# A change to a kernel

A Trainium2 kernel in raw Bass. Each change is traced through the code before it is run; then its result is given, and at the end why.

## The inputs

From the reference program:

~~~python
kernel_name = 'mk_adj_resnorm_d2_adj_r2_df4b3c'
_drawn_inputs = setup_inputs
def setup_inputs(seed: int=0):
    np.random.seed(seed)
    _w = jnp.asarray
    def _rec_inputs():
        import jax
        import jax.numpy as jnp
        _gk = jax.random.key(seed)
        x = -0.0002928 + 1 * jax.random.normal(jax.random.fold_in(_gk, 1), (4096, 256), jnp.float32)
        _a = jax.random.bernoulli(jax.random.fold_in(_gk, 2), 0.00195312, (4096, 4096))
        adj = _a.astype(jnp.int32)
        return (x, adj)
    x, adj = _rec_inputs()
    def _L0_gnn_setup():
        import jax, jax.numpy as jnp
        import numpy as np
        EPS = 1e-08
        key = jax.random.key(seed)
        k1, k2, k3 = jax.random.split(key, 3)
        N, IN_DIM, OUT_DIM = (4096, 256, 256)
        h = jax.random.normal(k1, (N, IN_DIM), dtype=jnp.float32)
        adj = jax.random.randint(k2, (N, N), 0, 2, dtype=jnp.int32)
        W = jax.random.normal(k3, (OUT_DIM, IN_DIM), dtype=jnp.float32) * (1.0 / np.sqrt(IN_DIM))
        return {'h': h, 'adj': adj, 'W': W}
    _L0_gnn_all = _L0_gnn_setup()
    _L0_gnn_in = {k: v for k, v in _L0_gnn_all.items() if k in ('W',)}
    del _L0_gnn_all
    def _L1_gnn_setup():
        import jax, jax.numpy as jnp
        import numpy as np
        N, D_IN, D_OUT = (4096, 256, 256)
        key = jax.random.key(seed)
        ks = jax.random.split(key, 8)
        scale_in = 1.0 / np.sqrt(D_IN)
        scale_cat = 1.0 / np.sqrt(2 * D_OUT)
        return {'x': jax.random.normal(ks[0], (N, D_IN), dtype=jnp.float32), 'adj': jax.random.randint(ks[1], (N, N), 0, 2, dtype=jnp.int32), 'W_self': jax.random.uniform(ks[2], (D_IN, D_OUT), jnp.float32, -scale_in, scale_in), 'b_self': jax.random.uniform(ks[3], (D_OUT,), jnp.float32, -scale_in, scale_in), 'W_nb': jax.random.uniform(ks[4], (D_IN, D_OUT), jnp.float32, -scale_in, scale_in), 'b_nb': jax.random.uniform(ks[5], (D_OUT,), jnp.float32, -scale_in, scale_in), 'W_comb': jax.random.uniform(ks[6], (2 * D_OUT, D_OUT), jnp.float32, -scale_cat, scale_cat), 'b_comb': jax.random.uniform(ks[7], (D_OUT,), jnp.float32, -scale_cat, scale_cat)}
    _L1_gnn_all = _L1_gnn_setup()
    _L1_gnn_in = {k: v for k, v in _L1_gnn_all.items() if k in ('W_self', 'b_self', 'W_nb', 'b_nb', 'W_comb', 'b_comb')}
    del _L1_gnn_all
    return {'x': x, 'adj': adj, 'L0_gnn_W': _L0_gnn_in['W'], 'L1_gnn_W_self': _L1_gnn_in['W_self'], 'L1_gnn_b_self': _L1_gnn_in['b_self'], 'L1_gnn_W_nb': _L1_gnn_in['W_nb'], 'L1_gnn_b_nb': _L1_gnn_in['b_nb'], 'L1_gnn_W_comb': _L1_gnn_in['W_comb'], 'L1_gnn_b_comb': _L1_gnn_in['b_comb']}
def setup_inputs(seed=0):
    import zlib
    import numpy as np
    out = dict(_drawn_inputs(seed))
    spreads = {}
    factors = {'L1_gnn_b_self': 6.224, 'L1_gnn_b_nb': 5.27, 'L1_gnn_b_comb': 3.169}
    for name, (base, spread) in spreads.items():
        noise = np.random.default_rng([zlib.crc32(name.encode()), seed]).standard_normal(out[name].shape)
        drawn = base * np.exp(spread * noise) if base else spread * noise
        out[name] = jnp.asarray(drawn.astype(out[name].dtype))
    for name, factor in factors.items():
        out[name] = (out[name] * factor).astype(out[name].dtype)
    return out
~~~

## The kernel

This version passes the check below. Parts that the changes do not touch are left out, as marked.

~~~python
import concourse.bass as bass
from concourse import mybir
from contextlib import ExitStack
import math
N, D, P = 4096, 256, 128
KD = D // P
NT = N // P
SUB = 4
SW = SUB * P
NS = N // SW
BITS = 8
NC = NT // BITS
UNITS = BITS // 2
UPS = NC * UNITS
QUARTER = N // 4
VW = 2 * D + 2
LOW = D + 2
EPS_SIM = 1e-8
EPS_LN = 1e-5
SIM_SCALE = 1024.0
VAL_TOP = 8192.0
X1_SCALE = 2048.0
MASK_ONE = 2.0
EXP_BIAS = -1.0 + 13.0 * math.log(2.0)
def gnn_kernel(nc, x, adj, w0, w_self, b_self, w_nb, b_nb, w_comb, b_comb, out):
    f32, f16, bf16 = mybir.dt.float32, mybir.dt.float16, mybir.dt.bfloat16
    u16, u8, i32 = mybir.dt.uint16, mybir.dt.uint8, mybir.dt.int32
    ALU, ACT, AX = mybir.AluOpType, mybir.ActivationFunctionType, mybir.AxisListType
    ds = bass.ds
    ctx = ExitStack()
    with ctx:
        def sb(name, shape, dt):
            return ctx.enter_context(nc.sbuf_tensor(name, shape, dt))
        def sem(name):
            return ctx.enter_context(nc.semaphore(name))
        X = sb("X", [P, NT, D], f32)
# ... lines 37 to 43 left out
        exps_split = sb("exps_split", [P, 2, 2, SUB, 2, P], f16)
# ... lines 45 to 81 left out
        bcomb_in = wst[:, 6, :]
        bcast = wstT[:, 6:8, :].rearrange("p a (b n) -> p (a b) n", n=P)
        mask_flat = mask[:, :, :].rearrange("p b w -> p (b w)")
        xT = mask_flat[:, 0:4 * SW].bitcast(f32).rearrange("p (t k n) -> p t k n", t=SUB, k=KD)
        unit = mask_flat[:, 4 * SW:8 * SW].bitcast(f16).rearrange("p (h t d) -> p h t d", h=2, t=SUB)
        mask16 = mask_flat.bitcast(f16).rearrange("p (b w) -> p b w", w=SW)
        mask_pairs = mask_flat.bitcast(f16).rearrange("p (q w) -> p q w", w=2 * SW)
        x1s = values
        Xc = X[:, :, :].rearrange("p (b c) d -> p c b d", c=NC)
        x1c = x1s[:, :, :].rearrange("p (b c) d -> p c b d", c=NC)
        late = similar[:, :, :, :].rearrange("p h k n -> p (h k n)").bitcast(f32)
        aggT = late[:, 0:1024].rearrange("p (k n) -> p k n", k=KD)
        x1T = late[:, 1024:2048].rearrange("p (t k n) -> p t k n", t=SUB, k=KD)
        feat = late[:, 2048:3072].rearrange("p (t d) -> p t d", d=D)
        result = late[:, 3072:4096].rearrange("p (t d) -> p t d", d=D)
        ps = ctx.enter_context(nc.psum_tensor("ps", [P, 8, 512], f32))
        ps_flat = ps[:, :, :].rearrange("p b w -> p (b w)")
        sim_ps = [ps_flat[:, 0:1024], ps_flat[:, 1024:2048]]
        word_ps = sim_ps[1].bitcast(bf16)
        out_ps = ps[:, 4:8, :]
        kept = nc.dram_tensor("kept_exps", (NS, NC, NS, P, SUB, 2, P), f16, kind="Internal").ap()
        x_first, x_rest, w_in, wc_in = sem("x_first"), sem("x_rest"), sem("w_in"), sem("wc_in")
        w0_ready = sem("w0_ready")
        consts, staged, ln_done = sem("consts"), sem("staged"), sem("layernorm_done")
        pool_step = sem("pool_step")
        w_t, w_tc = sem("w_transposed"), sem("w_copied")
        bc_done, fused, fused_copied = sem("bias_columns"), sem("weights_fused"), sem("fused_copied")
        xt_done, xt_copied = sem("x_transposed"), sem("x_copied")
        wh_done, wh_copied, sq_done = sem("wh_done"), sem("wh_copied"), sem("squares_done")
        n2_done, rn_done = sem("norm2_done"), sem("rnorm_done")
        unit_hi, unit_done = sem("unit_high"), sem("unit_done")
        ut_done, ut_copied = sem("unit_transposed"), sem("unit_copied")
        top_done, max_done, all_max, scale_done, vscale_done = (
            sem("row_max_done"), sem("max_done"), sem("all_max"), sem("scale_done"), sem("vscale_done"))
        vh_done, vl_done = sem("values_high"), sem("values_low")
        adj_ready = [sem("adj_ready0"), sem("adj_ready1")]
        bits_done, deg_done = sem("bits_done"), sem("deg_done")
        pairs_done, sums_done = sem("pairs_done"), sem("sums_done")
        kept_done = {b: sem(f"kept_done{b}") for b in range(1, NS)}
        mirror_ready = {b: sem(f"mirror_ready{b}") for b in range(NS - 1)}
        words_t, words_stored = sem("words_transposed"), sem("words_stored")
        unpacked, diag_done = sem("unpacked"), sem("diag_done")
        sims, exps, highs, lows, masked, attended = (
            sem("sims"), sem("exps"), sem("highs"), sem("lows"), sem("masked"), sem("attended"))
        rs_done, rs_scaled, attn_read = sem("rsum_done"), sem("rsum_scaled"), sem("attn_read")
        st_done, parts_done, var_done, rstd_done = (
            sem("stats_done"), sem("moment_parts"), sem("variance_done"), sem("rstd_done"))
        deg_sum, deg_max, rdeg_done = sem("deg_sum"), sem("deg_max"), sem("rdeg_done")
        x1_hi, x1_split = sem("x1_high"), sem("x1_split")
        mask_ready, mask_used = sem("mask_ready"), sem("mask_used")
        agg_copied = sem("agg_copied")
        x1t_done, x1t_copied = sem("x1_transposed"), sem("x1t_copied")
        feat_done, feat_b, feat_sum, feat_res = (
            sem("features_done"), sem("features_biased"), sem("features_summed"), sem("features_residual"))
        stored = sem("stored")
        block = ctx.enter_context(nc.Block())
        def since(eng, s, v):
            if not (isinstance(v, int) and v <= 0):
                eng.wait_ge(s, v)
        def pair_of(k):
            return UNITS - 1 - k % UNITS
        def computed(s, k):
            return [kk for kk in range(2) if 2 * pair_of(k) + kk >= s]
        def mirrored(s, k):
            return [kk for kk in range(2) if 2 * pair_of(k) + kk < s]
        def units_computed(s):
            return sum(1 for k in range(UNITS) if computed(s, k))
        def computed_before(s, c, k):
            return NC * sum(units_computed(i) for i in range(s)) + units_computed(s) * c + k
        VALUE_ORDER = [0] + list(range(NS - 1, 0, -1))
        def value_groups(k):
            return [(at, g) for at, g in enumerate(VALUE_ORDER)
                    if (g // 2 == pair_of(k) if g else k == 0)]
        def values_split(k):
            return sum(len(value_groups(i)) for i in range(k + 1))
        def unit_at(s, c, k):
            return UPS * s + UNITS * c + k
        def quarter(tile, r):
            return 4 * tile + r + 1
        @block.sync
        def _(sp):
            xv = x.rearrange("(t p) d -> p t d", p=P)
            sp.dma_start(stage[:, :, :], xv[:, 0:SUB, :]).then_inc(staged, 16)
            sp.dma_start(X[:, 0:2 * SUB, :], xv[:, 0:2 * SUB, :]).then_inc(x_first, 16)
            def load_adj(tile, r):
                sp.dma_start(adj_in[:, r % 2, :],
                             adj[ds(tile * P, P), r * QUARTER:(r + 1) * QUARTER]).then_inc(adj_ready[r % 2], 16)
            def next_adj(tile, r):
                sp.wait_ge(bits_done, quarter(tile, r))
                load_adj(tile if r < 2 else tile + 1, (r + 2) % 4)
            def stage_x(g):
                since(sp, xt_done, g)
                sp.dma_start(stage[:, :, :], X[:, ds(g * SUB, SUB), :]).then_inc(staged, 16)
            sp.wait_ge(x_first, 16)
            stage_x(1)
            sp.dma_start(X[:, 2 * SUB:NT, :], xv[:, 2 * SUB:NT, :]).then_inc(x_rest, 16)
            load_adj(0, 0)
            load_adj(0, 1)
            sp.wait_ge(x_rest, 16)
            with sp.Fori(2, NS - SUB + 1) as g:
                stage_x(g)
            with sp.Fori(0, SUB - 1) as t:
                stage_x(t + (NS - SUB + 1))
                for r in range(4):
                    next_adj(t, r)
            for r in range(4):
                next_adj(SUB - 1, r)
            def load_mirror(s, c, k):
                for kk in mirrored(s, k):
                    b = 2 * pair_of(k) + kk
                    since(sp, sims, unit_at(s, c, k) - 1)
                    sp.wait_ge(kept_done[s], 16 * NC * s)
                    sp.dma_start(mirror_in[:, k % 2, kk, :, :, :],
                                 kept[b, ds(c, 1), s, :, :, :, :].rearrange("o p t h n -> (o p) t h n")).then_inc(
                                     mirror_ready[b], 16)
            def keep_exps(s, c, k):
                for kk in computed(s, k):
                    b = 2 * pair_of(k) + kk
                    if b > s:
                        sp.wait_ge(lows, computed_before(s, c, k) + 1)
                        sp.dma_start(kept[s, :, b, :, ds(c, 1), :, :].rearrange("t p o h n -> p t (o h n)"),
                                     exps_split[:, k % 2, kk, :, :, :].rearrange("p t h n -> p t (h n)")).then_inc(
                                         kept_done[b], 16)
            def traffic(s, c):
                end = isinstance(c, int) and c == NC - 1
                for k in range(UNITS):
                    if k + 2 < UNITS:
                        load_mirror(s, c, k + 2)
                    elif not end:
                        load_mirror(s, c + 1, k - 2)
                    elif s + 1 < NS:
                        load_mirror(s + 1, 0, k - 2)
                    if s + 1 < NS and not (s + 2 == NS and end and k >= 2):
                        next_adj(SUB * (s + 1) + c, k)
                    keep_exps(s, c, k)
            for s in range(NS):
                with sp.Fori(0, NC - 1) as c:
                    traffic(s, c)
                traffic(s, NC - 1)
            def stage_x1(s):
                sp.dma_start(stage[:, :, :], X[:, ds(s * SUB, SUB), :]).then_inc(staged, 16)
            def store(s):
                sp.wait_ge(ln_done, NS + s + 1)
                sp.dma_start(out[ds(s * SW, SW), :].rearrange("(t p) d -> p t d", p=P),
                             result).then_inc(stored, 16)
            sp.wait_ge(ln_done, NS)
            stage_x1(0)
            with sp.Fori(1, NS) as s:
                sp.wait_ge(x1t_done, s)
                stage_x1(s)
# ... lines 232 to 235 left out
        def _(pool):
# ... lines 237 to 245 left out
            last.then_inc(consts, 1)
            with pool.Fori(0, NS) as g:
                pool.wait_ge(n2_done, g + 1)
                nc.gpsimd.tensor_tensor(out=rnorm[:], in0=rnorm[:], in1=minus_half[:], op=ALU.pow).then_inc(rn_done, 1)
            pool.wait_ge(max_done, 1)
            nc.gpsimd.partition_all_reduce(big[:, 1:2], big[:, 0:1], P, bass.bass_isa.ReduceOp.max).then_inc(all_max, 1)
            pool.wait_ge(all_max, 1)
            nc.gpsimd.tensor_tensor(out=big[:, 2:3], in0=big[:, 1:2], in1=minus_half[:, 0:1], op=ALU.pow)
            nc.gpsimd.tensor_tensor(out=big[:, 3:4], in0=big[:, 1:2], in1=plus_half[:], op=ALU.pow).then_inc(
                scale_done, 1)
            with pool.Fori(0, 2 * NS) as at:
                pool.wait_ge(var_done, at + 1)
                nc.gpsimd.tensor_tensor(out=rstd[:], in0=rstd[:], in1=minus_half[:], op=ALU.pow).then_inc(
                    rstd_done, 1)
        @block.tensor
        def _(pe):
            def transpose_weights(bank, w):
                for ko in range(KD):
                    for ki in range(KD):
                        last = nc.tensor.transpose(ps[:, bank, ki * D + ko * P:ki * D + (ko + 1) * P],
                                                   w[:, ko, ki * P:(ki + 1) * P], ident32[:])
                last.then_inc(w_t, 1)
# ... lines 268 to 270 left out
            def transpose_x(g):
                since(pe, xt_copied, g)
                pe.wait_ge(staged, 16 * g + 16)
                for t in range(SUB):
                    for k in range(KD):
                        at = (t * KD + k) * P
                        last = nc.tensor.transpose(ps_flat[:, at:at + P],
                                                   stage[:, t, k * P:(k + 1) * P], ident32[:])
                last.then_inc(xt_done, 1)
            def project(g):
                pe.wait_ge(xt_copied, g + 1)
                pe.wait_ge(w_tc, 1)
                since(pe, wh_copied, g)
                for t in range(SUB):
                    for k in range(KD):
                        last = nc.tensor.matmul(ps_flat[:, 1024 + t * D:1024 + (t + 1) * D], xT[:, t, k, :],
                                                w0T[:, k, :], start=(k == 0), stop=(k == KD - 1))
                last.then_inc(wh_done, 1)
            def transpose_unit(g):
                pe.wait_ge(unit_done, g + 1)
                since(pe, ut_copied, g)
                dst = ps_flat[:, 3072:4096].bitcast(f16)
                for h in range(2):
                    for k in range(KD):
                        for t in range(SUB):
                            at = (h * KD + k) * SW + t * P
                            last = nc.tensor.transpose(dst[:, at:at + P], unit[:, h, t, k * P:(k + 1) * P],
                                                       ident16[:])
                last.then_inc(ut_done, 1)
            transpose_x(0)
            transpose_x(1)
            project(0)
            with pe.Fori(1, NS - 1) as g:
                transpose_x(g + 1)
                project(g)
# ... lines 306 to 326 left out
            def similarities(s, c, k):
                n = unit_at(s, c, k)
                since(pe, masked, n - 1)
                for kk in mirrored(s, k):
                    b = 2 * pair_of(k) + kk
                    pe.wait_ge(mirror_ready[b], 16 * (NC * (s - b - 1) + c + 1))
                    dst = sim_ps[k % 2][:, kk * SW:(kk + 1) * SW].bitcast(f16)
                    for h in range(2):
                        for t in range(SUB):
                            at = h * SW + t * P
                            last = nc.tensor.transpose(dst[:, at:at + P], mirror_in[:, k % 2, kk, t, h, :], ident16[:])
                for kk in computed(s, k):
                    jb = NC * (2 * pair_of(k) + kk) + c
                    terms = [(hj, hi, d) for hj, hi in ((0, 0), (0, 1), (1, 0)) for d in range(KD)]
                    for i, (hj, hi, d) in enumerate(terms):
                        last = nc.tensor.matmul(sim_ps[k % 2][:, kk * SW:(kk + 1) * SW],
                                                similar[:, hj, d, ds(jb * P, P)],
                                                similar[:, hi, d, s * SW:(s + 1) * SW],
                                                start=(i == 0), stop=(i == len(terms) - 1))
                last.then_inc(sims, 1)
            def attend(s, c, k):
                n = unit_at(s, c, k)
                first = isinstance(c, int) and c == 0 and k == 0
                end = isinstance(c, int) and c == NC - 1 and k == UNITS - 1
                pe.wait_ge(masked, n + 1)
                if s == 0 and isinstance(c, int) and c == 0:
                    pe.wait_ge(vl_done, values_split(k))
                if first:
                    since(pe, attn_read, s)
                for kk in range(2):
                    jb = NC * (2 * pair_of(k) + kk) + c
                    row = values[:, ds(jb, 1), :].rearrange("p o w -> p (o w)")
                    for t in range(SUB):
                        hi = Ph[:, k, kk, t * P:(t + 1) * P]
                        lo = Pl[:, k, kk, t * P:(t + 1) * P]
                        nc.tensor.matmul(out_ps[:, t, 0:D + 1], hi, row[:, 0:D + 1],
                                         start=first and kk == 0, stop=False, skip_group_check=True)
                        nc.tensor.matmul(out_ps[:, t, 0:D], hi, row[:, LOW:LOW + D],
                                         start=False, stop=False, skip_group_check=True)
                        last = nc.tensor.matmul(out_ps[:, t, 0:D + 1], lo, row[:, 0:D + 1],
                                                start=False, stop=end and kk == 1, skip_group_check=True)
                last.then_inc(attended, 1)
            def transpose_words(s):
                pe.wait_ge(sums_done, 3 * SUB * (s + 1))
                since(pe, masked, UPS * s)
                for t in range(SUB):
                    for c in range(NC):
                        last = nc.tensor.transpose(word_ps[:, c * SW + t * P:c * SW + (t + 1) * P],
                                                   row_words[:, t, c * P:(c + 1) * P], identb[:])
                last.then_inc(words_t, 1)
            def attention_tile(s, begin):
                if begin:
                    pe.wait_ge(ut_copied, NS)
                else:
                    attend(s - 1, NC - 1, UNITS - 2)
                similarities(s, 0, 0)
                if begin:
                    pe.wait_ge(fused_copied, 2)
                transpose_words(s)
                if not begin:
                    attend(s - 1, NC - 1, UNITS - 1)
                pe.wait_ge(words_stored, 2 * s + 2)
                similarities(s, 0, 1)
                for q in range(2, UNITS):
                    similarities(s, 0, q)
                    attend(s, 0, q - 2)
                with pe.Fori(1, NC) as c:
                    for q in range(UNITS):
                        similarities(s, c, q)
                        attend(s, c - 1 if q < 2 else c, (q - 2) % UNITS)
            for s in range(NS):
                attention_tile(s, s == 0)
            for k in (UNITS - 2, UNITS - 1):
                attend(NS - 1, NC - 1, k)
            def aggregate(s, c, begin):
                first = isinstance(c, int) and c == 0
                end = isinstance(c, int) and c == NC - 1
                if begin:
                    pe.wait_ge(x1_split, 1 if first else c + 2)
                for b in range(BITS):
                    pe.wait_ge(mask_ready, BITS * (NC * s + c) + b + 1)
                    if begin and first and b == BITS - 1:
                        pe.wait_ge(x1_split, 2)
                    for k in range(KD):
                        for h in range(2):
                            jb = NC * b + c
                            at = (LOW if h else 0) + k * P
                            last = nc.tensor.matmul(ps[:, k, :],
                                                    x1s[:, ds(jb, 1), at:at + P].rearrange("p o n -> p (o n)"),
                                                    mask16[:, b, :],
                                                    start=first and b == 0 and h == 0,
                                                    stop=end and b == BITS - 1 and h == 1, skip_group_check=True)
                    last.then_inc(mask_used, 1)
            def transpose_x1(s):
                since(pe, x1t_copied, s)
                pe.wait_ge(staged, 16 * (NS + s + 1))
                for t in range(SUB):
                    for k in range(KD):
                        at = 1024 + (t * KD + k) * P
                        last = nc.tensor.transpose(
                            ps_flat[:, at:at + P],
                            stage[:, t, k * P:(k + 1) * P], ident32[:])
                last.then_inc(x1t_done, 1)
            def features(s):
                pe.wait_ge(x1t_copied, s + 1)
                pe.wait_ge(agg_copied, 2 * s + 2)
                since(pe, feat_sum, s)
                for t in range(SUB):
                    for k in range(KD):
                        nc.tensor.matmul(ps[:, 4 + t, 0:D], x1T[:, t, k, :], M1[:, k, :],
                                         start=(k == 0), stop=(k == KD - 1))
                    for k in range(KD):
                        last = nc.tensor.matmul(ps[:, 4 + t, D:2 * D], aggT[:, k, t * P:(t + 1) * P], M2[:, k, :],
                                                start=(k == 0), stop=(k == KD - 1))
                last.then_inc(feat_done, 1)
            def layer_tile(s, begin):
                if not begin:
                    pe.wait_ge(agg_copied, 2 * s)
                aggregate(s, 0, begin)
                if not begin:
                    features(s - 1)
                with pe.Fori(1, NC - 1) as c:
                    aggregate(s, c, begin)
                aggregate(s, NC - 1, begin)
                transpose_x1(s)
            layer_tile(0, True)
            with pe.Fori(1, NS) as s:
                layer_tile(s, False)
            features(NS - 1)
        @block.scalar
        def _(act):
            def rows(w):
                return w.rearrange("(k p) d -> p k d", p=P)
            act.dma_start(w0_in, rows(w0)).then_inc(w0_ready, 16)
            for dst, w in ((wself_in, w_self), (wnb_in, w_nb)):
                act.dma_start(dst, rows(w)).then_inc(w_in, 16)
            act.dma_start(wcomb_in, rows(w_comb)).then_inc(wc_in, 16)
            for i, b in enumerate((b_self, b_nb)):
                for k in range(KD):
                    act.dma_start(bcol[:, KD * i + k:KD * i + k + 1],
                                  b[k * P:(k + 1) * P].rearrange("(p o) -> p o", o=1)).then_inc(wc_in, 16)
            act.dma_start(bcomb_in, b_comb.rearrange("(o d) -> o d", o=1).broadcast_to([P, D])).then_inc(wc_in, 16)
            def keep_wh(g):
                act.wait_ge(wh_done, g + 1)
                wh = Wh[:, ds(g * SUB, SUB), :]
                nc.scalar.copy(wh, ps_flat[:, 1024:2048].rearrange("p (t d) -> p t d", d=D)).then_inc(wh_copied, 1)
                act.wait_ge(wh_copied, g + 1)
                for t in range(SUB):
                    last = nc.scalar.activation(sign_junk[:, t * D:(t + 1) * D],
                                                Wh[:, ds(g * SUB + t, 1), :].rearrange("p o d -> p (o d)"),
                                                ACT.Square, accum_out=norm2[:, ds(g * SUB + t, 1)])
                last.then_inc(sq_done, 1)
            def keep_unit(g):
                act.wait_ge(ut_done, g + 1)
                nc.scalar.copy(similar[:, :, :, ds(g * SW, SW)].rearrange("p h k n -> p (h k) n"),
                               ps_flat[:, 3072:4096].bitcast(f16).rearrange("p (a n) -> p a n", a=2 * KD)).then_inc(
                                   ut_copied, 1)
            def count_degree(tile, r, squared=None):
                act.wait_ge(bits_done, quarter(tile, r))
                act.wait_ge(sq_done, NS if squared is None else squared)
                since(act, deg_done, quarter(tile, r) - 1)
                nc.scalar.activation(sign_junk[:], bits[:, r % 2, :], ACT.Sign,
                                     accum_out=degree[:, ds(tile, 1), r:r + 1].rearrange("p o h -> p (o h)")
                                     ).then_inc(deg_done, 1)
            keep_wh(0)
            with act.Fori(1, NS - SUB - 1) as g:
                keep_wh(g)
                keep_unit(g - 1)
            with act.Fori(NS - SUB - 1, NS - 1) as g:
                keep_wh(g)
                keep_unit(g - 1)
                for r in range(4):
                    count_degree(g - (NS - SUB - 1), r, g + 1)
            keep_wh(NS - 1)
            keep_unit(NS - 2)
            for i, wT in enumerate((wselfT, wnbT)):
                act.wait_ge(w_t, 2 + i)
                nc.scalar.copy(wT, ps[:, 4 + i, :].rearrange("p (k d) -> p k d", k=KD)).then_inc(w_tc, 1)
            act.wait_ge(fused, 1)
            nc.scalar.copy(M1[:, :, :], ps[:, 4, :].rearrange("p (k d) -> p k d", k=KD))
            nc.scalar.copy(M2[:, :, :], ps[:, 5, :].rearrange("p (k d) -> p k d", k=KD)).then_inc(fused_copied, 1)
            keep_unit(NS - 1)
            def high_values(k):
                for _, g in value_groups(k):
                    nc.scalar.activation(values[:, g * SUB:(g + 1) * SUB, 0:D], Wh[:, g * SUB:(g + 1) * SUB, :],
                                         ACT.Copy, scale=big[:, 2:3]).then_inc(vh_done, 1)
            act.wait_ge(vscale_done, 1)
            high_values(0)
            def unit_exps(s, c, k):
                kks = computed(s, k)
                if not kks:
                    return
                f = computed_before(s, c, k)
                z = sim_ps[k % 2][:, kks[0] * SW:2 * SW]
                act.wait_ge(sims, unit_at(s, c, k) + 1)
                nc.scalar.activation(z, z, ACT.Exp, bias=exp_bias[:], scale=1.0 / SIM_SCALE ** 2).then_inc(exps, 1)
                act.wait_ge(exps, f + 1)
                since(act, masked, unit_at(s, c, k) - 1)
                for sp_, cp in (((s, c),) if k >= 2 else ((s, c - 1),)):
                    if isinstance(cp, int) and cp < 0:
                        sp_, cp = s - 1, NC - 1
                    if sp_ >= 0:
                        for kk in computed(sp_, k + 2):
                            b = 2 * pair_of(k + 2) + kk
                            if b > sp_:
                                act.wait_ge(kept_done[b], 16 * (NC * sp_ + cp + 1))
                nc.scalar.copy(exps_split[:, k % 2, kks[0]:2, :, 0, :].rearrange("p k t n -> p (k t) n"),
                               z.rearrange("p (t n) -> p t n", n=P)).then_inc(highs, 1)
            def iteration(s, c, begin):
                for k in range(UNITS):
                    if begin and k == 0:
                        act.wait_ge(words_t, s + 1)
                        act.wait_ge(vl_done, NS if s else 1)
                        nc.scalar.copy(words[:, s, 0, :], word_ps[:, 0:SW]).then_inc(words_stored, 1)
                    unit_exps(s, c, k)
                    if begin and k == 0:
                        nc.scalar.copy(words[:, s, 1:NC, :].rearrange("p c w -> p (c w)"),
                                       word_ps[:, SW:NC * SW]).then_inc(words_stored, 1)
                    if begin and s == 0 and k + 1 < UNITS:
                        high_values(k + 1)
                    if s + 1 < NS:
                        count_degree(SUB * (s + 1) + c, k)
            for s in range(NS):
                iteration(s, 0, True)
                with act.Fori(1, NC) as c:
                    iteration(s, c, False)
            def high_x1(c, b0, b1):
                nc.scalar.mul(x1c[:, c, b0:b1, 0:D], Xc[:, c, b0:b1, :], X1_SCALE).then_inc(x1_hi, 1)
            act.wait_ge(attended, UPS * NS)
            act.wait_ge(ln_done, NS - 1)
            high_x1(0, 0, BITS - 1)
            act.wait_ge(ln_done, NS)
            high_x1(0, BITS - 1, BITS)
            for c in range(1, NC):
                high_x1(c, 0, BITS)
            with act.Fori(0, NS) as s:
                act.wait_ge(mask_used, BITS * NC * (s + 1))
                since(act, feat_done, s)
                nc.scalar.mul(aggT[:, 0, :], ps[:, 0, :], 1.0 / (MASK_ONE * X1_SCALE)).then_inc(agg_copied, 1)
                act.wait_ge(x1t_done, s + 1)
                nc.scalar.copy(x1T, ps_flat[:, 1024:2048].rearrange("p (t k n) -> p t k n", t=SUB, k=KD)).then_inc(
                    x1t_copied, 1)
        @block.vector
        def _(dve):
            dve.wait_ge(w_t, 1)
            nc.vector.tensor_copy(w0T, ps[:, 4, :].rearrange("p (k d) -> p k d", k=KD)).then_inc(w_tc, 1)
            nc.vector.memset(values[:, :, D:D + 2], 1.0)
            def copy_xt(g):
                dve.wait_ge(xt_done, g + 1)
                since(dve, wh_done, g)
                nc.vector.tensor_copy(xT, ps_flat[:, 0:1024].rearrange("p (t k n) -> p t k n", t=SUB, k=KD)).then_inc(
                    xt_copied, 1)
            def guard_norms(g):
                dve.wait_ge(sq_done, g + 1)
                since(dve, unit_done, g)
                nc.vector.tensor_scalar(rnorm[:], norm2[:, ds(g * SUB, SUB)], EPS_SIM, 1.0 / SIM_SCALE ** 2,
                                        ALU.add, ALU.mult).then_inc(n2_done, 1)
            def split_units(g):
                dve.wait_ge(rn_done, g + 1)
                since(dve, ut_done, g)
                for t in range(SUB):
                    row = Wh[:, ds(g * SUB + t, 1), :].rearrange("p o d -> p (o d)")
                    last = nc.vector.tensor_scalar(unit[:, 0, t, :], row, rnorm[:, t:t + 1], None, ALU.mult)
                last.then_inc(unit_hi, 1)
                dve.wait_ge(unit_hi, g + 1)
                for t in range(SUB):
                    row = Wh[:, ds(g * SUB + t, 1), :].rearrange("p o d -> p (o d)")
                    last = nc.vector.scalar_tensor_tensor(unit[:, 1, t, :], row, rnorm[:, t:t + 1],
                                                          unit[:, 0, t, :], ALU.mult, ALU.subtract)
                last.then_inc(unit_done, 1)
            def pack(tile, r):
                m = quarter(tile, r)
                dve.wait_ge(adj_ready[r % 2], 16 * (2 * tile + r // 2) + 16)
                since(dve, deg_done, m - 2)
                since(dve, pairs_done, m - 2)
                for i in range(2):
                    last = nc.vector.tensor_scalar(bits[:, r % 2, i * SW:(i + 1) * SW],
                                                   adj_in[:, r % 2, i * SW:(i + 1) * SW],
                                                   0, float(2 ** (2 * r + i)), ALU.is_gt, ALU.mult)
                last.then_inc(bits_done, 1)
                dve.wait_ge(bits_done, m)
                since(dve, sums_done, 3 * tile + r - 1)
                nc.vector.tensor_tensor(out=pair[:, r % 2, :], in0=bits[:, r % 2, 0:SW],
                                        in1=bits[:, r % 2, SW:2 * SW], op=ALU.add).then_inc(pairs_done, 1)
                dve.wait_ge(pairs_done, m)
            def add_pair(s, t, r):
                tile = SUB * s + t
                if r == 0:
                    return
                if r == 1:
                    since(dve, words_t, s)
                row = row_words[:, ds(t, 1), :].rearrange("p o w -> p (o w)")
                if r > 1:
                    dve.wait_ge(sums_done, 3 * tile + r - 1)
                nc.vector.tensor_tensor(out=row, in0=pair[:, 0, :] if r == 1 else row, in1=pair[:, r % 2, :],
                                        op=ALU.add).then_inc(sums_done, 1)
            copy_xt(0)
# ... lines 624 to 627 left out
            last.then_inc(bc_done, 1)
            with dve.Fori(0, NS - SUB - 1) as g:
                copy_xt(g + 1)
                guard_norms(g)
                split_units(g)
            def group_and_words(g):
                copy_xt(g + 1)
                for r in range(4):
                    pack(g - (NS - SUB - 1), r)
                    add_pair(0, g - (NS - SUB - 1), r)
                    if r == 1:
                        guard_norms(g)
                split_units(g)
            group_and_words(NS - SUB - 1)
            with dve.Fori(NS - SUB, NS - 1) as g:
                group_and_words(g)
            guard_norms(NS - 1)
            dve.wait_ge(sq_done, NS)
            nc.vector.tensor_reduce(out=big[:, 0:1], in_=norm2[:], op=ALU.max, axis=AX.X).then_inc(top_done, 1)
            dve.wait_ge(top_done, 1)
            nc.vector.tensor_scalar(big[:, 0:1], big[:, 0:1], EPS_SIM, None, ALU.add).then_inc(max_done, 1)
            split_units(NS - 1)
            dve.wait_ge(fused, 1)
            nc.vector.tensor_tensor(out=bias[:], in0=ps[:, 3, 0:D], in1=bcomb_in, op=ALU.add).then_inc(
                fused_copied, 1)
            dve.wait_ge(scale_done, 1)
            nc.vector.tensor_scalar(big[:, 2:3], big[:, 2:3], VAL_TOP, None, ALU.mult)
            nc.vector.tensor_scalar(big[:, 3:4], big[:, 3:4], 1.0 / VAL_TOP, None, ALU.mult).then_inc(vscale_done, 1)
            dve.wait_ge(vscale_done, 1)
            def low_values(k):
                for at, g in value_groups(k):
                    dve.wait_ge(vh_done, at + 1)
                    nc.vector.scalar_tensor_tensor(values[:, g * SUB:(g + 1) * SUB, LOW:LOW + D],
                                                   Wh[:, g * SUB:(g + 1) * SUB, :], big[:, 2:3],
                                                   values[:, g * SUB:(g + 1) * SUB, 0:D],
                                                   ALU.mult, ALU.subtract).then_inc(vl_done, 1)
            low_values(0)
            def unpack(s, c, k):
                n = unit_at(s, c, k)
                since(dve, masked, n - (UNITS - 1))
                w = words[:, s, ds(c, 1), :].rearrange("p a w -> p (a w)")
                for b in (2 * pair_of(k), 2 * pair_of(k) + 1):
                    last = nc.vector.tensor_scalar(mask[:, b, :], w, 14 - b, 0x4000,
                                                   ALU.logical_shift_left, ALU.bitwise_and)
                last.then_inc(unpacked, 1)
                if s // 2 == pair_of(k):
                    dve.wait_ge(unpacked, n + 1)
                    own = mask16[:, s, ds(c * P, P)]
                    nc.vector.tensor_tensor(out=own, in0=own, in1=diag2[:], op=ALU.max).then_inc(diag_done, 1)
            def unit_low(s, c, k):
                kks = computed(s, k)
                if not kks:
                    return
                dve.wait_ge(highs, computed_before(s, c, k) + 1)
                split = exps_split[:, k % 2, kks[0]:2, :, :, :].rearrange("p k t h n -> p (k t) h n")
                z = sim_ps[k % 2][:, kks[0] * SW:2 * SW].rearrange("p (t n) -> p t n", n=P)
                nc.vector.tensor_tensor(out=split[:, :, 1, :], in0=z, in1=split[:, :, 0, :],
                                        op=ALU.subtract).then_inc(lows, 1)
            def unit_mask(s, c, k):
                n = unit_at(s, c, k)
                dve.wait_ge(unpacked, n + 1)
                if s // 2 == pair_of(k):
                    dve.wait_ge(diag_done, NC * s + c + 1)
                since(dve, attended, n - (UNITS - 1))
                if mirrored(s, k):
                    dve.wait_ge(sims, n + 1)
                for kk in mirrored(s, k):
                    exps_t = sim_ps[k % 2][:, kk * SW:(kk + 1) * SW].bitcast(f16)
                    for h, dst in enumerate((Ph, Pl)):
                        last = nc.vector.tensor_tensor(out=dst[:, k, kk, :], in0=exps_t[:, h * SW:(h + 1) * SW],
                                                       in1=mask16[:, 2 * pair_of(k) + kk, :], op=ALU.mult)
                kks = computed(s, k)
                if kks:
                    dve.wait_ge(lows, computed_before(s, c, k) + 1)
                    b = 2 * pair_of(k)
                    m = mask16[:, b + kks[0]:b + 2, :].rearrange("p k (t n) -> p (k t) n", n=P)
                    split = exps_split[:, k % 2, kks[0]:2, :, :, :].rearrange("p k t h n -> p (k t) h n")
# ... lines 705 to 709 left out
            def read_attention(s):
# ... lines 711 to 714 left out
                dve.wait_ge(rs_done, s + 1)
                nc.vector.tensor_scalar(rsum[:], rsum[:], big[:, 3:4], None, ALU.mult).then_inc(rs_scaled, 1)
                dve.wait_ge(rs_scaled, s + 1)
                for t in range(SUB):
# ... lines 719 to 722 left out
            def moments_of(tiles, at):
# ... lines 724 to 733 left out
                dve.wait_ge(parts_done, 2 * at + 1)
                nc.vector.tensor_scalar(mean[:], mean_sum[:], 0.5, None, ALU.mult)
                nc.vector.tensor_tensor(out=gap2[:], in0=mean_gap[:], in1=mean_gap[:], op=ALU.mult)
                nc.vector.tensor_scalar(squares[:], squares[:], 1.0 / D, EPS_LN, ALU.mult, ALU.add).then_inc(
# ... lines 738 to 741 left out
            def normalise(dst, tiles, at):
                dve.wait_ge(rstd_done, at + 1)
                for t in range(SUB):
                    last = nc.vector.tensor_scalar(dst(t), tiles(t), mean[:, t:t + 1], rstd[:, t:t + 1],
                                                   ALU.subtract, ALU.mult)
                last.then_inc(ln_done, 1)
            def x_tile(s):
                return lambda t: X[:, ds(SUB * s + t, 1), :].rearrange("p o d -> p (o d)")
            def mixed_tile(t):
                return mixed[:, t, :]
            def iteration(s, c, finish):
                for k in range(UNITS):
                    if finish and k == 0:
                        dve.wait_ge(words_stored, 2 * s + 1)
                    elif finish and k == 1:
                        dve.wait_ge(words_stored, 2 * s + 2)
                    unpack(s, c, k)
                    unit_low(s, c, k)
                    unit_mask(s, c, k)
                    if finish and s > 0 and k == 0:
                        read_attention(s - 1)
                    if s + 1 < NS:
                        pack(SUB * (s + 1) + c, k)
                        add_pair(s + 1, c, k)
                    if finish and s > 0 and k == 1:
                        dve.wait_ge(attn_read, s)
                        moments_of(mixed_tile, s - 1)
                    if finish and s > 0 and k == 3:
                        normalise(x_tile(s - 1), mixed_tile, s - 1)
                    if finish and s == 0 and k + 1 < UNITS:
                        low_values(k + 1)
            for s in range(NS):
                iteration(s, 0, True)
                with dve.Fori(1, NC) as c:
                    iteration(s, c, False)
            def unpack_late(s, c, begin):
                w = words[:, ds(s, 1), ds(c, 1), :].rearrange("p o a w -> p (o a w)")
                for b in range(BITS):
                    if not begin:
                        dve.wait_ge(mask_used, BITS * (NC * s + c - 1) + b + 1)
                    nc.vector.tensor_scalar(mask[:, b, :], w, 14 - b, 0x4000,
                                            ALU.logical_shift_left, ALU.bitwise_and).then_inc(mask_ready, 1)
            dve.wait_ge(deg_done, 4 * NT)
            nc.vector.tensor_reduce(out=rdeg[:], in_=degree[:], op=ALU.add, axis=AX.X).then_inc(deg_sum, 1)
            dve.wait_ge(deg_sum, 1)
            nc.vector.tensor_scalar(rdeg[:], rdeg[:], 1.0, None, ALU.max).then_inc(deg_max, 1)
            dve.wait_ge(deg_max, 1)
            nc.vector.reciprocal(rdeg[:], rdeg[:]).then_inc(rdeg_done, 1)
            dve.wait_ge(masked, UPS * NS)
            unpack_late(0, 0, True)
            def low_x1(c, b0, b1, at):
                dve.wait_ge(x1_hi, at)
                nc.vector.scalar_tensor_tensor(x1c[:, c, b0:b1, LOW:LOW + D], Xc[:, c, b0:b1, :], X1_SCALE,
                                               x1c[:, c, b0:b1, 0:D], ALU.mult, ALU.subtract).then_inc(x1_split, 1)
# ... lines 796 to 804 left out
            def keep_aggregate(s):
                dve.wait_ge(mask_used, BITS * NC * (s + 1))
                since(dve, feat_done, s)
                nc.vector.tensor_scalar(aggT[:, 1, :], ps[:, 1, :], 1.0 / (MASK_ONE * X1_SCALE), None,
                                        ALU.mult).then_inc(agg_copied, 1)
            def sum_features(s):
# ... lines 811 to 822 left out
                nc.vector.scalar_tensor_tensor(feat, feat, 0.0, X[:, ds(SUB * s, SUB), :],
                                               ALU.max, ALU.add).then_inc(feat_res, 1)
            def finish_features(s):
                dve.wait_ge(feat_res, s + 1)
                moments_of(lambda t: feat[:, t, :], NS + s)
                since(dve, stored, 16 * s)
                normalise(lambda t: result[:, t, :], lambda t: feat[:, t, :], NS + s)
            def layer_tile(s, begin):
                if not begin:
                    unpack_late(s, 0, False)
                unpack_late(s, 1, False)
                if not begin:
                    sum_features(s - 1)
                unpack_late(s, 2, False)
                if not begin:
                    finish_features(s - 1)
                unpack_late(s, 3, False)
                keep_aggregate(s)
            layer_tile(0, True)
            with dve.Fori(1, NS) as s:
                layer_tile(s, False)
            sum_features(NS - 1)
            finish_features(NS - 1)
_INS = ['x', 'adj', 'L0_gnn_W', 'L1_gnn_W_self', 'L1_gnn_b_self', 'L1_gnn_W_nb', 'L1_gnn_b_nb',
        'L1_gnn_W_comb', 'L1_gnn_b_comb']
def kernel(**inputs):
    import numpy as _np
    import concourse.bacc as _bacc
    from concourse import mybir as _mybir
    from concourse.bass_utils import run_bass_kernel_spmd as _run
    nc = _bacc.Bacc("TRN2", target_bir_lowering=False, num_devices=1)
    arrays, args = {}, []
    for name in _INS:
        a = _np.ascontiguousarray(inputs[name])
        arrays[f"in_{name}_dram"] = a
        args.append(nc.dram_tensor(f"in_{name}_dram", a.shape, _mybir.dt.from_np(a.dtype), kind="ExternalInput").ap())
    args.append(nc.dram_tensor("out_0_dram", (N, D), _mybir.dt.float32, kind="ExternalOutput").ap())
    gnn_kernel(nc, *args)
    r = _run(nc, [arrays], core_ids=[0])
    return r.results[0]["out_0_dram"]
~~~

## The check

Each version is built for the chip and then run in the instruction-level simulator with its race detector on. The run must end, and the outputs must be finite and agree with the reference within bounds. A version can fail by a data race, a semaphore race, a deadlock, NaN or inf, wrong values, a read of memory that it has not written, or a refusal by the build. The simulator fills memory that was never written with NaN and refuses most reads of bytes that still belong to an earlier tile.

## Change 1, to the kernel above

~~~diff
--- before.py
+++ after.py
@@ -144,6 +144,16 @@
             return [kk for kk in range(2) if 2 * pair_of(k) + kk >= s]
         def mirrored(s, k):
             return [kk for kk in range(2) if 2 * pair_of(k) + kk < s]
+        def kept_blocks(s, k):
+            return [2 * pair_of(k) + kk for kk in computed(s, k) if 2 * pair_of(k) + kk > s]
+        def last_in_buffer(s, c, k):
+            if k >= 2:
+                return s, c, k - 2
+            if isinstance(c, int) and c == 0:
+                s, c = s - 1, NC
+            if s < 0:
+                return None
+            return s, c - 1, max(i for i in (k, k + 2) if computed(s, i))
         def units_computed(s):
             return sum(1 for k in range(UNITS) if computed(s, k))
         def computed_before(s, c, k):
@@ -492,11 +502,15 @@
             with act.Fori(1, NS - SUB - 1) as g:
                 keep_wh(g)
                 keep_unit(g - 1)
-            with act.Fori(NS - SUB - 1, NS - 1) as g:
+            with act.Fori(NS - SUB - 1, NS - 2) as g:
                 keep_wh(g)
                 keep_unit(g - 1)
                 for r in range(4):
                     count_degree(g - (NS - SUB - 1), r, g + 1)
+            keep_wh(NS - 2)
+            keep_unit(NS - 3)
+            for r in range(3):
+                count_degree(SUB - 1, r, NS - 1)
             keep_wh(NS - 1)
             keep_unit(NS - 2)
             for i, wT in enumerate((wselfT, wnbT)):
@@ -522,14 +536,11 @@
                 nc.scalar.activation(z, z, ACT.Exp, bias=exp_bias[:], scale=1.0 / SIM_SCALE ** 2).then_inc(exps, 1)
                 act.wait_ge(exps, f + 1)
                 since(act, masked, unit_at(s, c, k) - 1)
-                for sp_, cp in (((s, c),) if k >= 2 else ((s, c - 1),)):
-                    if isinstance(cp, int) and cp < 0:
-                        sp_, cp = s - 1, NC - 1
-                    if sp_ >= 0:
-                        for kk in computed(sp_, k + 2):
-                            b = 2 * pair_of(k + 2) + kk
-                            if b > sp_:
-                                act.wait_ge(kept_done[b], 16 * (NC * sp_ + cp + 1))
+                before = last_in_buffer(s, c, k)
+                if before:
+                    s0, c0, k0 = before
+                    for b in kept_blocks(s0, k0):
+                        act.wait_ge(kept_done[b], 16 * (NC * s0 + c0 + 1))
                 nc.scalar.copy(exps_split[:, k % 2, kks[0]:2, :, 0, :].rearrange("p k t n -> p (k t) n"),
                                z.rearrange("p (t n) -> p t n", n=P)).then_inc(highs, 1)
             def iteration(s, c, begin):
@@ -544,8 +555,9 @@
                                        word_ps[:, SW:NC * SW]).then_inc(words_stored, 1)
                     if begin and s == 0 and k + 1 < UNITS:
                         high_values(k + 1)
-                    if s + 1 < NS:
-                        count_degree(SUB * (s + 1) + c, k)
+                    tile = SUB * (s + 1) + c
+                    if s + 1 < NS or (begin and k == 0):
+                        count_degree(tile if k else tile - 1, (k - 1) % 4)
             for s in range(NS):
                 iteration(s, 0, True)
                 with act.Fori(1, NC) as c:
~~~

### Trace

1. The diff, in order.
 - Helpers: `kept_blocks(s, k)` lists the computed blocks with b > s. `last_in_buffer(s, c, k)` names the previous user of `exps_split[:, k % 2]`.
 - Scalar prologue: the loop over g is now 3..5, with g = 6 written out. It counts only r = 0, 1, 2 of tile 3 (`bits`, `sign_junk`, `degree`, `deg_done`).
 - `unit_exps`: the waits on `kept_done[b]` are chosen through the helpers.
 - `iteration`: `count_degree` runs one quarter later, as `(tile if k else tile - 1, (k - 1) % 4)`. At s = 7 it runs only for begin and k = 0.

2. Are all 128 quarters counted, once and in order? g = 3, 4, 5 give tiles 0, 1, 2, so `deg_done` reaches 12. The unrolled g = 6 adds quarters 13, 14, 15. At (0,0,0), tile = 4, so the call is `count_degree(3, 3)`, quarter 4*3+3+1 = 16. Next, k = 1, 2, 3 give tile 4, r = 0, 1, 2, quarters 17, 18, 19. At (0, c=1, 0), tile = 5 gives (4, 3), quarter 20. In the middle, (3, c=2, 0) has tile 18 and counts (17, 3), quarter 72. At (6, 3, 1..3), tile 31 gives quarters 125, 126, 127. At (7,0,0), tile = 32 gives (31, 3), quarter 128. The internal wait is `since(act, deg_done, quarter(tile, r) - 1)`, always exactly the preceding count. The vector side's `dve.wait_ge(deg_done, 4 * NT)` = 128 is met, and every `degree` column is written before the reduce.

3. Can `bits` be overwritten while the late count reads it? `pack` waits `since(dve, deg_done, m - 2)`, and quarter m shares its half with m - 2. Quarter 18 writes half 1 only after count 16. The wait names the count, not a place in the program, so the delay cannot break it.

4. Does the delay close a cycle? Number units n = 16s + 4c + k. Vector unit n packs m = 17 + n and needs `deg_done` 15 + n, which scalar unit n - 1 produces after its exps. Scalar unit n counts quarter 16 + n and needs the `bits_done` of vector unit n - 1. Vector `unit_low(n)` needs `highs` from scalar `unit_exps(n)`, which is issued before the count in that unit. Scalar `unit_exps(n)` needs `masked` n - 1, that is, units up to n - 2. Every edge points to an earlier unit or an earlier place in the same one. At n = 0, pack 17 needs count 15, from the prologue. At n = 1, pack 18 needs count 16, at scalar unit 0. Pack 128 at (6,3,3) needs 126, counted at (6,3,2). No cycle.

5. Prologue: `pack(3, 3)`, m = 16, needs `deg_done` 14. Scalar counts 13 and 14 at g = 6 after `keep_wh(6)` and `keep_unit(5)`. `keep_unit(5)` needs `split_units(5)`, which comes at the vector engine's g = 5. `guard_norms(6)` needs `sq_done` 7, given by `keep_wh(6)`. The explicit `squared` argument NS - 1 = 7 equals that count. All close.

6. The first unit of a tile: before its count, scalar waits `words_t` s + 1, which needs `sums_done` 12(s+1) and `masked` 16s. The sums end at vector unit (s-1, 3, 3), or in the prologue for s = 0, so neither depends on the count at (s,0,0). For s = 0, `high_values(1)` precedes count 16, while `low_values(1)` follows pack 17; pack 17 needs only count 15. The orders agree.

7. `sign_junk`: quarter 16 now writes it after `keep_wh(7)`. The count waits `sq_done` NS = 8 and `deg_done` 15, which orders it behind both kinds of writer. `keep_wh(7)` now follows count 15; the page "VectorE: DVE Perf Modes" of the Trainium skill warns only of same-engine read-after-write. Here both are writes of a scratch tile nothing printed reads, and the PSUM page gives the scalar queue strict FIFO issue. Issue order alone does not prove completion order, but the four Squares in `keep_wh` stand behind `act.wait_ge(wh_copied, g + 1)`, which the scalar copy issued after count 15 raises. Whether an allocation in the left-out lines overlaps `sign_junk` cannot be seen.

8. Which units write `exps_split`? `computed` is nonempty for all k at s = 0, 1; for k = 0..2 at s = 2, 3; for k = 0, 1 at s = 4, 5; for k = 0 alone at s = 6, 7. For k >= 2 the previous user is (s, c, k - 2), always computed when k is. For k < 2 it is the larger computed index of k and k + 2 in the previous c. At c = 0 the helper sets s - 1 and c = NC and then returns NC - 1 = 3. At s = 0, c = 0 it returns None. The `max` never sees an empty list, since computed(s, k) implies computed(s - 1, k).

9. Do the waits cover the DMAs that read the buffer? At (4, c, 0), k + 2 is not computed, so the helper gives (4, c - 1, 0), blocks 6 and 7; the old lines formed no wait there. At (3, c, 0) the last user is k = 2, with block 3 only and nothing kept, but scalar already waited for k = 0's stores at k = 2. At (1, c, 1) the last user is k = 3, nothing kept, and k = 3 waited for k = 1. At (4, 0, 1) the helper gives (3, 3, 1), blocks 4 and 5, value 16*(12+3+1) = 256. At (7, 0, 0) it gives (6, 3, 0), block 7, value 16*28 = 448, the total block 7 ever receives. The old waits are a subset of the new ones.

10. Can a wait be met by a different DMA's increments? `kept_done[b]` gets 16 per (s, c), in order. The next store of b needs `lows` of a later use of that buffer, and that needs the scalar copy behind this wait. So no second store of b is in flight when 16*J is awaited, which respects the DMA page's warning about two in-flight DMAs sharing a semaphore.

11. Do the added waits hang? Scalar (4, c, 0) needs SP `traffic(4, c-1, 0)`: `load_mirror` needs `sims` of that unit, `next_adj` needs its pack, and `keep_exps` needs its `lows`. The pack needs only the count one unit earlier, and four units lie between. At (2, c, 1), SP unit n - 4 is likewise earlier. For (7,0,0), `traffic(6, 3, 0)` needs pack 17 + 108 = 125, already produced. No cycle.

12. Operands: `tile - 1` goes through `ds` with c in 1..3, so `degree` indices stay within 0..31. No new instruction kind or memory appears.

13. Weighing: no fault was found. The riskiest access is the delayed read of `bits` for quarter 16 and after; `since(dve, deg_done, m - 2)` closes it. Next is the rewrite of `exps_split`, closed by `act.wait_ge(kept_done[b], 16 * (NC * s0 + c0 + 1))`. The small remaining doubt lies in left-out allocations. The forecast is that the version passes.

Verdict before the run: it passes the check (chance of passing: 92 in 100).

### Result

The version passed the check.

## Why change 1 passed

A near version failed with a data race:

~~~text
RaceCondition: Single-core race (core 0)
WRITE(exps_split) without proper synchronization with prior op READ(exps_split) that updates kept_done4 to 208, but this WRITE only waited on kept_done4 >= 192. The prior op is SDMA packets on HWDGE queue of SP (qSPDynamicHW) engines 0,1,2,3,4,5,6,7,8,9,10,11,12,13,14,15 (#167 on engine 0).
[cut]
~~~

From that version to this one:

~~~diff
--- before.py
+++ after.py
@@ -145,4 +145,14 @@
         def mirrored(s, k):
             return [kk for kk in range(2) if 2 * pair_of(k) + kk < s]
+        def kept_blocks(s, k):
+            return [2 * pair_of(k) + kk for kk in computed(s, k) if 2 * pair_of(k) + kk > s]
+        def last_in_buffer(s, c, k):
+            if k >= 2:
+                return s, c, k - 2
+            if isinstance(c, int) and c == 0:
+                s, c = s - 1, NC
+            if s < 0:
+                return None
+            return s, c - 1, max(i for i in (k, k + 2) if computed(s, i))
         def units_computed(s):
             return sum(1 for k in range(UNITS) if computed(s, k))
@@ -527,12 +537,9 @@
                 act.wait_ge(exps, f + 1)
                 since(act, masked, unit_at(s, c, k) - 1)
-                for sp_, cp in (((s, c),) if k >= 2 else ((s, c - 1),)):
-                    if isinstance(cp, int) and cp < 0:
-                        sp_, cp = s - 1, NC - 1
-                    if sp_ >= 0:
-                        for kk in computed(sp_, k + 2):
-                            b = 2 * pair_of(k + 2) + kk
-                            if b > sp_:
-                                act.wait_ge(kept_done[b], 16 * (NC * sp_ + cp + 1))
+                before = last_in_buffer(s, c, k)
+                if before:
+                    s0, c0, k0 = before
+                    for b in kept_blocks(s0, k0):
+                        act.wait_ge(kept_done[b], 16 * (NC * s0 + c0 + 1))
                 nc.scalar.copy(exps_split[:, k % 2, kks[0]:2, :, 0, :].rearrange("p k t n -> p (k t) n"),
                                z.rearrange("p (t n) -> p t n", n=P)).then_inc(highs, 1)
~~~

The weak place in the message is half 1 of `exps_split` in row block s = 3. Block 4 is stored at (3, 0, 1), which brings `kept_done4` to 16·13 = 208. The next write of that half is at (3, 1, 1), because `computed(3, 3)` is empty.

The near version looks only at `computed(sp_, k + 2)`, here `computed(3, 3)`, so it forms no wait. Its message names the pair: 208 against 192. The 192 fits the wait at (3, 0, 0) on `kept_done3`, whose store was issued after that of block 4.

Here `max(i for i in (k, k + 2) if computed(s, i))` gives k0 = 1, and scalar waits for 208 on `kept_done[4]` and `kept_done[5]`.

The kernel before the change has the same narrow lines. Its `count_degree(17, 0)` at (3, 1, 0) needs an adjacency load that SP issues at `next_adj(16, 2)`, after the store. The deciding rule rests on the DMA page: an engine's semaphore write lands only after its earlier writes; here the load and the store are both on SP's queue and use the same engines. The delayed count at (3, 1, 0) is (16, 3), loaded at `next_adj(16, 1)`, before the store. That this load gave the protection is inferred from the code and the page. At s = 2 the old wait on `kept_done3` still covers the earlier store of block 4.

On a chip. No chip run of this version is shown, and a pass in the simulator leaves that open.

The trace in hindsight. The forecast was right. Steps 8 and 9 decided it: they list the computed units and show that the new waits cover the last kept store in each half. Step 9 did not work out (3, 1, 1), the write that the near version's message concerns; its (4, 0, 1) case, 256 on blocks 4 and 5, shows the same branch. Steps 2 to 6 did not note that delaying the count removes an indirect order between stores and scalar, so the new waits became necessary. Step 7 left open an overlap of `sign_junk` in left-out lines; the pass settles that for the checker only.

To carry over. When a change delays a wait on a later DMA, list which earlier DMAs on the same engines that wait also covered. Then check that each reused buffer half waits for its last actual reader, including trips where the usual alternate user is absent.
